# A change to a kernel

A Trainium2 kernel in raw Bass. Each change is traced through the code before it is run; then its result is given, and at the end why.

## The inputs

From the reference program:

~~~python
kernel_name = 'mk_vit_tower_d1_tok_img256_r4_cb7ea9'
~~~

The reference program's inputs, by name, type and shape:

~~~text
x: float32 [4, 64, 128, 64]
L0_tok_W: float32 [64, 1152]
L0_attn_wq: float32 [64, 64]
L0_attn_wk: float32 [64, 64]
L0_attn_wv: float32 [64, 64]
L0_attn_wa: float32 [64, 128]
L0_attn_wg: float32 [64, 64]
L0_attn_wo: float32 [64, 64]
L0_attn_gn_weight: float32 [64]
L0_attn_gn_bias: float32 [64]
L0_attn_bias: float32 [64]
L0_ffn_gate_w: float32 [64, 8]
L0_ffn_gate_b: float32 [8]
L0_ffn_W1: float32 [8, 64, 128]
L0_ffn_b1: float32 [8, 128]
L0_ffn_W2: float32 [8, 128, 64]
L0_ffn_b2: float32 [8, 64]
~~~

## The kernel

This version passes the check below.

~~~python
from contextlib import ExitStack
import concourse.bass as bass
from concourse import mybir
ALU = mybir.AluOpType
ACT = mybir.ActivationFunctionType
F32 = mybir.dt.float32
F32R = mybir.dt.float32r
BF16 = mybir.dt.bfloat16
AX_X = mybir.AxisListType.X
B, C, T, V = 4, 64, 128, 64
WIN, HOP = 16, 8
NF = WIN // 2 + 1
G = 2 * NF
NWIN = T // HOP
D = 64
E, H = 8, 128
EPS = 1e-5
P = 128
DLO = 4
DHI = D // DLO
NG = 8
NCH = 2 * B
CH = 512
PAIRS = E // 2
WARM = 9
RS = 2
def vit_layer(nc, x, W, wg, wo, gn_bias, attn_bias, gate_w, gate_b, W1, b1, W2, b2, dft, ident, center, rank, sel, out):
    ctx = ExitStack()
    with ctx:
        def sb(name, shape, dt=F32):
            return ctx.enter_context(nc.sbuf_tensor(name, shape, dt))
        def sem(name):
            return ctx.enter_context(nc.semaphore(name))
        x_sb = [[sb(f"x_{pair}_{par}", [P, NWIN + 1, 2, V]) for par in range(2)] for pair in range(2)]
        warm = sb("warm", [P, 512], BF16)
        w_rows = sb("w_rows", [DLO * G, DHI, 2, C])
        dft_sb = sb("dft_sb", [DLO * G, DLO * WIN])
        w_eff = sb("w_eff", [P, 2, 4, D])
        ident_sb = sb("ident_sb", [P, P])
        center_sb = sb("center_sb", [P, P])
        wg_bd = sb("wg_bd", [P, P])
        wgc_bd = sb("wgc_bd", [P, P])
        wo_bd = sb("wo_bd", [P, P])
        gnb = sb("gnb", [P, 1])
        bias_b = sb("bias_b", [P, D])
        gate_b_b = sb("gate_b_b", [P, E])
        rank_b = sb("rank_b", [P, E])
        gw_raw = sb("gw_raw", [P, E])
        gw_r = sb("gw_r", [P, RS * E], F32R)
        w1_raw = sb("w1_raw", [P, E, H])
        w1_hi = sb("w1_hi", [P, E, H], F32R)
        w1_lo = sb("w1_lo", [P, E, H], F32R)
        w2_sb = sb("w2_sb", [P, E, D])
        b1_sb = sb("b1_sb", [P, E])
        b2_sb = sb("b2_sb", [P, PAIRS])
        sel_f = sb("sel_f", [RS * E, PAIRS, P])
        sel_sb = sb("sel_sb", [P, PAIRS, P], F32R)
        expo = sb("expo", [P, NG])
        hT_sb = sb("hT_sb", [P, CH])
        h_sb = sb("h_sb", [P, NG, D])
        hb_sb = sb("hb_sb", [P, NG, D])
        g_sb = sb("g_sb", [P, NG * D])
        th_sb = sb("th_sb", [P, NG * D])
        s_sb = sb("s_sb", [P, NG * D])
        sT_sb = sb("sT_sb", [P, CH])
        st1 = sb("st1", [P, NG, 6])
        st2 = sb("st2", [P, NG, 6])
        sm1 = sb("sm1", [P, 6, NG])
        sm2 = sb("sm2", [P, 6, NG])
        h2_all = sb("h2_all", [P, NCH * 4, D])
        xc_sb = sb("xc_sb", [P, NG, D])
        xn_sb = sb("xn_sb", [P, NG, D])
        split_sb = sb("split_sb", [P, NG, RS, D])
        xT_all = sb("xT_all", [P, NCH * CH], F32R)
        lz = sb("lz", [P, 6, 2 * NG, E])
        lm = sb("lm", [P, 7, 2 * NG])
        cw = sb("cw", [P, 2 * NG, E])
        cw_sp = sb("cw_sp", [P, 2 * NG, RS, E])
        cwT_all = sb("cwT_all", [P, NCH * CH], F32R)
        act_sb = sb("act_sb", [P, 4, CH])
        cwb_sb = sb("cwb_sb", [P, 2, CH])
        yw_sb = sb("yw_sb", [P, 2, CH])
        acc_sb = sb("acc_sb", [P, CH])
        fin_sb = sb("fin_sb", [P, CH])
        y_sb = sb("y_sb", [P, 4, D])
        o_sb = sb("o_sb", [P, 4, D])
        bank = [ctx.enter_context(nc.psum_tensor(f"bank{i}", [P, 512], F32)) for i in range(8)]
        HT_PS, HP_PS, GP_PS, ST_PS, WO_PS, LG_PS = (bank[i] for i in (0, 1, 2, 3, 4, 7))
        XT_PS = [bank[5], bank[6]]
        A_EARLY, A_LATE = [bank[0], bank[1], bank[0], bank[1]], [bank[4], bank[5], bank[0], bank[1]]
        CB_PS, Y_PS, OT_EARLY, OT_LATE = bank[2], [bank[3], bank[6]], bank[4], bank[7]
        x_ld = [[sem(f"x_ld_{pair}_{par}") for par in range(2)] for pair in range(2)]
        w_ld, id_ld, wg_ld, wo_ld, vec_ld, w1_ld, w2_ld, sel_ld = (
            sem(n) for n in "w_ld id_ld wg_ld wo_ld vec_ld w1_ld w2_ld sel_ld".split())
        warm_set, zeroed, w_twice = sem("warm_set"), sem("zeroed"), sem("w_twice")
        weff_mm, weff_ready, wgc_mm, wgc_ready = (sem(n) for n in "weff_mm weff_ready wgc_mm wgc_ready".split())
        wo_ready, gw_ready, w1_ready, sel_ready = (sem(n) for n in "wo_ready gw_ready w1_ready sel_ready".split())
        xa_used, tok_done, hT_ready, hp_done, hg_done, h_ready, var1, rstd1, g_ready, tanh_done = (
            sem(n) for n in "xa_used tok_done hT_ready hp_done hg_done h_ready var1 rstd1 g_ready tanh_done".split())
        s_ready, st_done, sT_ready, wo_done, hb_ready, h2_ready, var2, rstd2, xn_ready, xh_ready, xl_ready = (
            sem(n) for n in "s_ready st_done sT_ready wo_done hb_ready h2_ready var2 rstd2 xn_ready xh_ready xl_ready".split())
        xt_done, xT_ready, lg_done, z_ready, exp_done, cw_ready, ct_done, cwT_ready = (
            sem(n) for n in "xt_done xT_ready lg_done z_ready exp_done cw_ready ct_done cwT_ready".split())
        mm1_done, gelu_done, cb_done, cwb_ready, mm2_done, weighted, added, ot_done, y1_done, y_ready, out_st = (
            sem(n) for n in "mm1_done gelu_done cb_done cwb_ready mm2_done weighted added ot_done y1_done y_ready out_st".split())
        dve_step = sem("dve_step")
        def grp(ap):
            return ap.rearrange("p (j h d) -> p j h d", j=4, h=2)
        def is_first(c):
            return isinstance(c, int) and c == 0
        def move_w_eff(copy, half):
            rows = slice(64 * half, 64 * half + 64)
            for hop in range(2):
                p0 = HOP * hop + 4 * half
                for n, b in enumerate((HP_PS, GP_PS)):
                    src = b[rows, :].rearrange("c (h l p) -> c p l h", l=DLO, p=WIN)[:, p0:p0 + 4, :, :]
                    dst = w_eff[rows, hop, :, :].rearrange("c s (l m h) -> c s l m h", l=DLO, m=2)[:, :, :, n, :]
                    copy(dst, src).then_inc(weff_ready, 1)
        block = ctx.enter_context(nc.Block())
        @block.sync
        def _(sp):
            xv = x.rearrange("b c (m k s) v -> b c m k (s v)", k=4, s=2)
            wv = W.rearrange("(l h) (g c) -> l g h c", l=DLO, c=C)
            def load_x(b):
                for pair in range(2):
                    if b >= 2:
                        sp.wait_ge(tok_done if pair else xa_used, b - 1)
                    dst = x_sb[pair][b % 2]
                    for half in range(2):
                        rows = slice(64 * half, 64 * half + 64)
                        sp.dma_start(dst[rows, 0:NWIN, :, :].rearrange("c m s v -> c m (s v)"),
                                     xv[b, :, :, 2 * half + pair, :]).then_inc(x_ld[pair][b % 2], 16)
                        sp.dma_start(dst[rows, NWIN, :, :], x[b, :, T - 1:T, :].to_broadcast([C, 2, V])
                                     ).then_inc(x_ld[pair][b % 2], 16)
            for l in (0, 2):
                sp.dma_start(w_rows[G * l:G * l + G, :, 0, :], wv[l]).then_inc(w_ld, 16)
            load_x(0)
            load_x(1)
            for hi in range(2):
                sp.dma_start(w1_raw[64 * hi:64 * hi + 64, :, :], W1.rearrange("e d h -> d e h")).then_inc(w1_ld, 16)
            sp.dma_start(w2_sb[:, :, :], W2.rearrange("e h d -> h e d")).then_inc(w2_ld, 16)
            load_x(2)
            load_x(3)
            ov = out.rearrange("b (v h k j) d -> b h k v (j d)", h=2, k=2, j=4)
            with sp.Fori(0, B) as b:
                for hi in range(2):
                    sp.wait_ge(y_ready, 2 * b + hi + 1)
                    for j4 in range(2):
                        sp.dma_start(ov[b, hi, j4, :, :], o_sb[64 * j4:64 * j4 + 64, :, :].rearrange("v j d -> v (j d)")
                                     ).then_inc(out_st, 16)
            sp.wait_ge(out_st, 32 * NCH)
        @block.gpsimd
        def _(pool):
            for t in (wg_bd, wo_bd):
                nc.gpsimd.memset(t[:, :], 0.0).then_inc(zeroed, 1)
            nc.gpsimd.memset(expo[:, :], -0.5).then_inc(zeroed, 1)
            nc.gpsimd.memset(sel_sb[:, :, :].bitcast(F32), 0.0).then_inc(zeroed, 1)
            nc.gpsimd.memset(cwT_all[:, :].bitcast(F32), 0.0).then_inc(zeroed, 1)
            pool.wait_ge(zeroed, 3)
            pool.wait_ge(vec_ld, 16 * 8)
            def add_bias(b):
                pool.wait_ge(h_ready, b + 1)
                if b:
                    pool.wait_ge(h2_ready, b)
                nc.gpsimd.tensor_tensor(hb_sb[:, :, :], h_sb[:, :, :], bias_b[:, None, :].to_broadcast([P, NG, D]),
                                        ALU.add).then_inc(hb_ready, 1)
            def rsqrt(sm, ready, done, b):
                pool.wait_ge(ready, b + 1)
                nc.gpsimd.tensor_tensor(sm[:, 5, :], sm[:, 4, :], expo[:, :], ALU.pow).then_inc(done, 1)
            def low_part(b):
                pool.wait_ge(xn_ready, b + 1)
                pool.wait_ge(xh_ready, b + 1)
                nc.gpsimd.tensor_tensor(split_sb[:, :, 1, :], xn_sb[:, :, :], split_sb[:, :, 0, :], ALU.subtract
                                        ).then_inc(xl_ready, 1)
            def accumulate(c, k):
                pool.wait_ge(weighted, PAIRS * c + k + 1)
                dst = acc_sb if k < PAIRS - 1 else fin_sb
                if k > 1:
                    pool.wait_ge(added, 3 * c + k - 1)
                if k == PAIRS - 1 and not is_first(c):
                    pool.wait_ge(ot_done, c)
                nc.gpsimd.tensor_tensor(dst[:, :], yw_sb[:, k % 2, :], acc_sb[:, :], ALU.add).then_inc(added, 1)
            for b in range(3):
                rsqrt(sm1, var1, rstd1, b)
                if b:
                    rsqrt(sm2, var2, rstd2, b - 1)
                add_bias(b)
                if b:
                    low_part(b - 1)
            rsqrt(sm1, var1, rstd1, 3)
            rsqrt(sm2, var2, rstd2, 2)
            add_bias(3)
            low_part(2)
            accumulate(0, 1)
            accumulate(0, 2)
            rsqrt(sm2, var2, rstd2, 3)
            accumulate(0, 3)
            low_part(3)
            for c in range(1, 4):
                for k in range(1, PAIRS):
                    accumulate(c, k)
            with pool.Fori(4, NCH) as c:
                for k in range(1, PAIRS):
                    accumulate(c, k)
        @block.scalar
        def _(act):
            wv = W.rearrange("(l h) (g c) -> l g h c", l=DLO, c=C)
            act.dma_start(dft_sb[:, :], dft).then_inc(w_ld, 16)
            for l in (1, 3):
                act.dma_start(w_rows[G * l:G * l + G, :, 0, :], wv[l]).then_inc(w_ld, 16)
            act.dma_start(center_sb[:, :], center).then_inc(wg_ld, 16)
            act.dma_start(ident_sb[:, :], ident).then_inc(id_ld, 16)
            act.wait_ge(zeroed, 3)
            for hi in range(2):
                act.dma_start(wg_bd[64 * hi:64 * hi + 64, 64 * hi:64 * hi + 64], wg).then_inc(wg_ld, 16)
            for hi in range(2):
                act.dma_start(wo_bd[64 * hi:64 * hi + 64, 64 * hi:64 * hi + 64], wo).then_inc(wo_ld, 16)
                act.dma_start(gnb[64 * hi:64 * hi + 64, :], gn_bias.rearrange("(d o) -> d o", o=1)).then_inc(wo_ld, 16)
            act.dma_start(bias_b[:, :], attn_bias.rearrange("(o d) -> o d", o=1).to_broadcast([P, D])).then_inc(vec_ld, 16)
            act.dma_start(gate_b_b[:, :], gate_b.rearrange("(o e) -> o e", o=1).to_broadcast([P, E])).then_inc(vec_ld, 16)
            act.dma_start(rank_b[:, :], rank.to_broadcast([P, E])).then_inc(vec_ld, 16)
            act.dma_start(b1_sb[:, :], b1.rearrange("e h -> h e"), allow_slow_non_contiguous=True).then_inc(vec_ld, 16)
            b2v = b2.rearrange("(k i) d -> i d k", i=2)
            for i in range(2):
                act.dma_start(gw_raw[64 * i:64 * i + 64, :], gate_w).then_inc(vec_ld, 16)
                act.dma_start(b2_sb[64 * i:64 * i + 64, :], b2v[i], allow_slow_non_contiguous=True).then_inc(vec_ld, 16)
            act.dma_start(sel_f[:, :, :], sel).then_inc(sel_ld, 16)
            act.wait_ge(weff_mm, 1)
            move_w_eff(nc.scalar.copy, 1)
            def evac_hT(b):
                act.wait_ge(tok_done, b + 1)
                if b:
                    act.wait_ge(hg_done, b)
                nc.scalar.activation(hT_sb[:, :], HT_PS[:, :], ACT.Copy).then_inc(hT_ready, 1)
            def evac_h(b):
                act.wait_ge(hp_done, b + 1)
                if b:
                    act.wait_ge(var1, b)
                    act.wait_ge(hb_ready, b)
                nc.scalar.activation(h_sb[:, :, :].rearrange("p g d -> p (g d)"), HP_PS[:, :], ACT.Copy).then_inc(h_ready, 1)
            def tanh(b):
                act.wait_ge(g_ready, b + 1)
                if b:
                    act.wait_ge(s_ready, b)
                nc.scalar.activation(th_sb[:, :], g_sb[:, :], ACT.Tanh, scale=0.5).then_inc(tanh_done, 1)
            def evac_sT(b):
                act.wait_ge(st_done, b + 1)
                if b:
                    act.wait_ge(wo_done, b)
                nc.scalar.activation(sT_sb[:, :], (WO_PS if b == 3 else ST_PS)[:, :], ACT.Copy).then_inc(sT_ready, 1)
            def high_part(b):
                act.wait_ge(xn_ready, b + 1)
                if b:
                    act.wait_ge(xt_done, 2 * b)
                nc.scalar.activation(split_sb[:, :, 0, :].bitcast(F32R), xn_sb[:, :, :], ACT.Copy).then_inc(xh_ready, 1)
            def evac_xT(b, half):
                act.wait_ge(xt_done, 2 * b + half + 1)
                c = 2 * b + half
                nc.scalar.activation(xT_all[:, c * CH:(c + 1) * CH], XT_PS[0 if b >= 2 else half][:, :], ACT.Copy
                                     ).then_inc(xT_ready, 1)
            def exp(g0, n, count):
                act.wait_ge(z_ready, count)
                nc.scalar.activation(lz[:, 2, g0:g0 + n, :], lz[:, 1, g0:g0 + n, :], ACT.Exp).then_inc(exp_done, 1)
            def evac_cwT(c):
                act.wait_ge(ct_done, c + 1)
                if c == 0:
                    act.wait_ge(zeroed, 5)
                nc.scalar.activation(cwT_all[0:RS * E, c * CH:(c + 1) * CH], XT_PS[0][0:RS * E, :], ACT.Copy
                                     ).then_inc(cwT_ready, 1)
            def moe(c, k, A):
                p = PAIRS * c + k
                for i in range(2):
                    e = 2 * k + i
                    act.wait_ge(mm1_done, E * c + e + 1)
                    if i == 0 and not (is_first(c) and k < 2):
                        act.wait_ge(mm2_done, p - 1)
                    nc.scalar.activation(act_sb[:, e % 4, :], A[e % 4][:, :], ACT.Gelu, bias=b1_sb[:, e:e + 1]
                                         ).then_inc(gelu_done, 1)
                act.wait_ge(cb_done, p + 1)
                if not (is_first(c) and k < 2):
                    act.wait_ge(weighted, p - 1)
                nc.scalar.activation(cwb_sb[:, k % 2, :], CB_PS[:, :], ACT.Copy).then_inc(cwb_ready, 1)
            evac_hT(0)
            for b in range(3):
                evac_h(b)
                tanh(b)
                if b:
                    high_part(b - 1)
                evac_hT(b + 1)
                evac_sT(b)
                if b == 2:
                    exp(0, NG, 1)
                if b:
                    evac_xT(b - 1, 0)
                    evac_xT(b - 1, 1)
            evac_h(3)
            exp(NG, NG, 2)
            evac_cwT(0)
            evac_cwT(1)
            moe(0, 0, A_EARLY)
            tanh(3)
            moe(0, 1, A_EARLY)
            evac_sT(3)
            moe(0, 2, A_EARLY)
            high_part(2)
            moe(0, 3, A_EARLY)
            evac_xT(2, 0)
            moe(1, 0, A_EARLY)
            evac_xT(2, 1)
            moe(1, 1, A_EARLY)
            evac_cwT(2)
            evac_cwT(3)
            high_part(3)
            moe(1, 2, A_EARLY)
            evac_xT(3, 0)
            moe(1, 3, A_EARLY)
            evac_xT(3, 1)
            moe(2, 0, A_EARLY)
            moe(2, 1, A_EARLY)
            exp(0, 2 * NG, 3)
            moe(2, 2, A_EARLY)
            moe(2, 3, A_EARLY)
            for k in range(PAIRS):
                moe(3, k, A_EARLY)
            for c in range(4, NCH):
                evac_cwT(c)
            with act.Fori(4, NCH) as c:
                for k in range(PAIRS):
                    moe(c, k, A_LATE)
        @block.vector
        def _(dve):
            steps = [0]
            def link(ins):
                steps[0] += 1
                ins.then_inc(dve_step, 1)
                dve.wait_ge(dve_step, steps[0])
            nc.vector.memset(warm[:, :], 0.0).then_inc(warm_set, 1)
            dve.wait_ge(w_ld, 16 * (DLO + 1))
            nc.vector.tensor_copy(w_rows[:, :, 1, :], w_rows[:, :, 0, :]).then_inc(w_twice, 1)
            dve.wait_ge(weff_mm, 1)
            move_w_eff(nc.vector.tensor_copy, 0)
            dve.wait_ge(wgc_mm, 1)
            nc.vector.tensor_copy(wgc_bd[:, :], ST_PS[:, 0:P]).then_inc(wgc_ready, 1)
            dve.wait_ge(wo_ld, 16 * 4)
            nc.vector.tensor_scalar(wo_bd[:, :], wo_bd[:, :], gnb[:, 0:1], 0.5, ALU.mult, ALU.mult).then_inc(wo_ready, 1)
            def prep_gate():
                dve.wait_ge(vec_ld, 16 * 8)
                link(nc.vector.tensor_copy(gw_r[:, 0:E], gw_raw[:, :]))
                nc.vector.tensor_tensor(gw_r[:, E:2 * E], gw_raw[:, :], gw_r[:, 0:E].bitcast(F32), ALU.subtract
                                        ).then_inc(gw_ready, 1)
            def prep_w1(part):
                es = slice(4 * part, 4 * part + 4)
                dve.wait_ge(w1_ld, 32)
                link(nc.vector.tensor_copy(w1_hi[:, es, :], w1_raw[:, es, :]))
                nc.vector.tensor_tensor(w1_lo[:, es, :], w1_raw[:, es, :], w1_hi[:, es, :].bitcast(F32), ALU.subtract
                                        ).then_inc(w1_ready, 1)
            def prep_sel():
                dve.wait_ge(sel_ld, 16)
                dve.wait_ge(zeroed, 4)
                nc.vector.tensor_copy(sel_sb[0:RS * E, :, :], sel_f[:, :, :]).then_inc(sel_ready, 1)
            def variance(src, st, sm, done, mean):
                for g in range(NG):
                    nc.vector.bn_stats(st[:, g, :], src[:, g, :]).then_inc(dve_step, 1)
                steps[0] += NG
                dve.wait_ge(dve_step, steps[0])
                me, m2e, mo, m2o = (st[:, :, k] for k in (1, 2, 4, 5))
                nc.vector.tensor_tensor(sm[:, 1, :], m2e, m2o, ALU.add).then_inc(dve_step, 1)
                if mean:
                    nc.vector.tensor_tensor(sm[:, 2, :], me, mo, ALU.add).then_inc(dve_step, 1)
                nc.vector.tensor_tensor(sm[:, 0, :], me, mo, ALU.subtract).then_inc(dve_step, 1)
                steps[0] += 3 if mean else 2
                dve.wait_ge(dve_step, steps[0])
                link(nc.vector.tensor_tensor(sm[:, 3, :], sm[:, 0, :], sm[:, 0, :], ALU.mult))
                link(nc.vector.scalar_tensor_tensor(sm[:, 0, :], sm[:, 3, :], D / 4.0, sm[:, 1, :], ALU.mult, ALU.add))
                nc.vector.tensor_scalar(sm[:, 4, :], sm[:, 0, :], 1.0 / D, EPS, ALU.mult, ALU.add).then_inc(done, 1)
                if mean:
                    nc.vector.tensor_scalar(sm[:, 3, :], sm[:, 2, :], 0.5, None, ALU.mult).then_inc(dve_step, 1)
                    steps[0] += 1
            def ln1_stats(b):
                dve.wait_ge(h_ready, b + 1)
                variance(h_sb, st1, sm1, var1, False)
            def scale_g(b):
                dve.wait_ge(rstd1, b + 1)
                dve.wait_ge(hg_done, b + 1)
                nc.vector.tensor_tensor(g_sb[:, :].rearrange("p (g d) -> p g d", g=NG),
                                        GP_PS[:, :].rearrange("p (g d) -> p g d", g=NG),
                                        sm1[:, 5, :, None].to_broadcast([P, NG, D]), ALU.mult).then_inc(g_ready, 1)
            def silu(b):
                dve.wait_ge(tanh_done, b + 1)
                if b:
                    dve.wait_ge(st_done, b)
                nc.vector.scalar_tensor_tensor(s_sb[:, :], th_sb[:, :], 1.0, g_sb[:, :], ALU.add, ALU.mult
                                               ).then_inc(s_ready, 1)
            def residual(b):
                dve.wait_ge(wo_done, b + 1)
                dve.wait_ge(hb_ready, b + 1)
                nc.vector.tensor_tensor(h2_all[:, 8 * b:8 * b + 8, :].rearrange("p (h j) d -> p j h d", h=2),
                                        grp(WO_PS[:, :]), grp(hb_sb[:, :, :].rearrange("p g d -> p (g d)")),
                                        ALU.add).then_inc(h2_ready, 1)
            def ln2_stats(b):
                dve.wait_ge(h2_ready, b + 1)
                variance(h2_all[:, 8 * b:8 * b + 8, :], st2, sm2, var2, True)
            def ln2_center(b):
                dve.wait_ge(dve_step, steps[0])
                link(nc.vector.tensor_tensor(xc_sb[:, :, :], h2_all[:, 8 * b:8 * b + 8, :],
                                             sm2[:, 3, :, None].to_broadcast([P, NG, D]), ALU.subtract))
            def ln2_scale(b):
                dve.wait_ge(rstd2, b + 1)
                if b:
                    dve.wait_ge(xh_ready, b)
                    dve.wait_ge(xl_ready, b)
                nc.vector.tensor_tensor(xn_sb[:, :, :], xc_sb[:, :, :], sm2[:, 5, :, None].to_broadcast([P, NG, D]),
                                        ALU.mult).then_inc(xn_ready, 1)
            def logits(g0, n, count):
                dve.wait_ge(lg_done, count)
                lg = LG_PS[:, 16 * g0:16 * (g0 + n)].rearrange("p (g k e) -> p g k e", g=n, k=2)
                gs, bc = slice(g0, g0 + n), [P, n, E]
                link(nc.vector.tensor_tensor(lz[:, 0, gs, :], lg[:, :, 0, :], gate_b_b[:, None, :].to_broadcast(bc), ALU.add))
                link(nc.vector.tensor_tensor(lz[:, 3, gs, :], lg[:, :, 1, :], lz[:, 0, gs, :], ALU.add))
                link(nc.vector.tensor_reduce(lm[:, 0, gs], lz[:, 3, gs, :], AX_X, ALU.max))
                nc.vector.tensor_tensor(lz[:, 1, gs, :], lz[:, 3, gs, :], lm[:, 0, gs, None].to_broadcast(bc),
                                        ALU.subtract).then_inc(z_ready, 1)
            def route_first(g0, n, count):
                gs, bc = slice(g0, g0 + n), [P, n, E]
                z, ex, key, hot1 = (lz[:, k, gs, :] for k in (1, 2, 3, 4))
                dve.wait_ge(z_ready, count)
                link(nc.vector.scalar_tensor_tensor(key, z, 0.0, rank_b[:, None, :].to_broadcast(bc), ALU.is_equal, ALU.mult))
                link(nc.vector.tensor_reduce(lm[:, 3, gs], key, AX_X, ALU.max))
                link(nc.vector.tensor_tensor(hot1, key, lm[:, 3, gs, None].to_broadcast(bc), ALU.is_equal))
                dve.wait_ge(exp_done, count)
                link(nc.vector.tensor_reduce(lm[:, 1, gs], ex, AX_X, ALU.add))
                link(nc.vector.reciprocal(lm[:, 2, gs], lm[:, 1, gs]))
            def route_second(g0, n):
                gs, bc = slice(g0, g0 + n), [P, n, E]
                ex, key, hot1, rest = (lz[:, k, gs, :] for k in (2, 3, 4, 5))
                link(nc.vector.scalar_tensor_tensor(rest, hot1, -2.0, ex, ALU.mult, ALU.add))
                link(nc.vector.tensor_reduce(lm[:, 4, gs], rest, AX_X, ALU.max))
                link(nc.vector.tensor_tensor(key, rest, lm[:, 4, gs, None].to_broadcast(bc), ALU.is_equal))
                link(nc.vector.tensor_tensor(key, key, rank_b[:, None, :].to_broadcast(bc), ALU.mult))
                link(nc.vector.tensor_reduce(lm[:, 5, gs], key, AX_X, ALU.max))
                link(nc.vector.tensor_tensor(rest, key, lm[:, 5, gs, None].to_broadcast(bc), ALU.is_equal))
            def route_weights(g0, n, ct):
                gs, bc = slice(g0, g0 + n), [P, n, E]
                ex, key, hot1, hot2 = (lz[:, k, gs, :] for k in (2, 3, 4, 5))
                link(nc.vector.tensor_tensor(key, hot1, hot2, ALU.add))
                link(nc.vector.tensor_tensor(key, ex, key, ALU.mult))
                link(nc.vector.tensor_tensor(cw[:, gs, :], key, lm[:, 2, gs, None].to_broadcast(bc), ALU.mult))
                if ct:
                    dve.wait_ge(ct_done, ct)
                link(nc.vector.tensor_copy(cw_sp[:, gs, 0, :].bitcast(F32R), cw[:, gs, :]))
                nc.vector.tensor_tensor(cw_sp[:, gs, 1, :], cw[:, gs, :], cw_sp[:, gs, 0, :], ALU.subtract
                                        ).then_inc(cw_ready, 1)
            def weigh(c, k):
                p = PAIRS * c + k
                dve.wait_ge(mm2_done, p + 1)
                dve.wait_ge(cwb_ready, p + 1)
                if k == 0:
                    if not is_first(c):
                        dve.wait_ge(added, 3 * c)
                elif not (is_first(c) and k < 3):
                    if k == 3:
                        dve.wait_ge(added, 3 * c + 1)
                    else:
                        dve.wait_ge(added, 3 * c)
                nc.vector.scalar_tensor_tensor((acc_sb[:, :] if k == 0 else yw_sb[:, k % 2, :]), Y_PS[k % 2][:, :],
                                               b2_sb[:, k:k + 1], cwb_sb[:, k % 2, :], ALU.add, ALU.mult
                                               ).then_inc(weighted, 1)
            def finish(c, OT_PS):
                dve.wait_ge(ot_done, c + 1)
                ot = OT_PS[:, :].rearrange("p (j k d) -> p j k d", j=4, k=2)
                nc.vector.tensor_tensor(y_sb[:, :, :], ot[:, :, 0, :], h2_all[:, bass.ts(c, 4), :], ALU.add
                                        ).then_inc(y1_done, 1)
                dve.wait_ge(y1_done, c + 1)
                if not is_first(c):
                    dve.wait_ge(out_st, 32 * c)
                nc.vector.tensor_tensor(o_sb[:, :, :], ot[:, :, 1, :], y_sb[:, :, :], ALU.add).then_inc(y_ready, 1)
            for b in range(3):
                ln1_stats(b)
                if b:
                    residual(b - 1)
                    ln2_stats(b - 1)
                scale_g(b)
                if b:
                    ln2_center(b - 1)
                else:
                    prep_gate()
                silu(b)
                if b:
                    ln2_scale(b - 1)
                if b < 2:
                    prep_w1(b)
                else:
                    prep_sel()
                    logits(0, NG, 1)
                    route_first(0, NG, 1)
                    route_second(0, NG)
                    route_weights(0, NG, 0)
            logits(NG, NG, 2)
            ln1_stats(3)
            residual(2)
            scale_g(3)
            ln2_stats(2)
            weigh(0, 0)
            silu(3)
            ln2_center(2)
            weigh(0, 1)
            ln2_scale(2)
            route_first(NG, NG, 2)
            weigh(0, 2)
            residual(3)
            route_second(NG, NG)
            weigh(0, 3)
            route_weights(NG, NG, 2)
            ln2_stats(3)
            weigh(1, 0)
            ln2_center(3)
            ln2_scale(3)
            weigh(1, 1)
            weigh(1, 2)
            finish(0, OT_EARLY)
            weigh(1, 3)
            weigh(2, 0)
            logits(0, 2 * NG, 4)
            weigh(2, 1)
            route_first(0, 2 * NG, 3)
            weigh(2, 2)
            finish(1, OT_EARLY)
            route_second(0, 2 * NG)
            weigh(2, 3)
            route_weights(0, 2 * NG, 4)
            weigh(3, 0)
            weigh(3, 1)
            weigh(3, 2)
            finish(2, OT_EARLY)
            weigh(3, 3)
            with dve.Fori(4, NCH) as c:
                weigh(c, 0)
                weigh(c, 1)
                weigh(c, 2)
                finish(c - 1, OT_LATE)
                weigh(c, 3)
            finish(NCH - 1, OT_LATE)
        @block.tensor
        def _(pe):
            mm = nc.tensor.matmul
            pe.wait_ge(warm_set, 1)
            for n in range(WARM):
                mm(bank[7][:, :], warm[:, 0:P], warm[:, :], start=True, stop=True, skip_group_check=True)
            pe.wait_ge(w_ld, 16 * (DLO + 1))
            pe.wait_ge(w_twice, 1)
            for h in range(DHI):
                ins = mm((HP_PS, GP_PS)[h // 8][:, 64 * (h % 8):64 * (h % 8) + 64],
                         w_rows[:, h, :, :].rearrange("k r c -> k (r c)"), dft_sb[:, :],
                         start=h % 8 == 0, stop=h % 8 == 7, skip_group_check=True)
            ins.then_inc(weff_mm, 1)
            pe.wait_ge(wg_ld, 16 * 3)
            mm(ST_PS[:, 0:P], center_sb[:, :], wg_bd[:, :], start=True, stop=True).then_inc(wgc_mm, 1)
            def tokenize(b):
                for pair in range(2):
                    pe.wait_ge(x_ld[pair][b % 2], 64 * (b // 2 + 1))
                    if pair == 0 and b:
                        pe.wait_ge(hT_ready, b)
                    for s in range(2):
                        for hop in range(2):
                            for hi in range(2):
                                first, last = (pair, s, hop) == (0, 0, 0), (pair, s, hop) == (1, 1, 1)
                                blk = 8 * hi + hop
                                win = x_sb[pair][b % 2][:, blk:blk + 8, s, :].rearrange("k (a j) v -> k j a v", a=2)
                                ins = mm(HT_PS[64 * hi:64 * hi + 64, :], w_eff[:, hop, 2 * pair + s, :], win,
                                         start=first, stop=last)
                    ins.then_inc(tok_done if pair else xa_used, 1)
            def h_and_gate(b):
                pe.wait_ge(hT_ready, b + 1)
                if b:
                    pe.wait_ge(h_ready, b)
                    pe.wait_ge(g_ready, b)
                for jj in range(4):
                    ins = nc.tensor.transpose(HP_PS[:, P * jj:P * jj + P], hT_sb[:, P * jj:P * jj + P], ident_sb[:, :])
                ins.then_inc(hp_done, 1)
                for jj in range(4):
                    ins = mm(GP_PS[:, P * jj:P * jj + P], hT_sb[:, P * jj:P * jj + P], wgc_bd[:, :],
                             start=jj == 0, stop=jj == 3, skip_group_check=True)
                ins.then_inc(hg_done, 1)
            def transpose_s(b):
                pe.wait_ge(s_ready, b + 1)
                if b:
                    pe.wait_ge(sT_ready, b)
                if b == 3:
                    pe.wait_ge(h2_ready, 3)
                for jj in range(4):
                    ins = nc.tensor.transpose((WO_PS if b == 3 else ST_PS)[:, P * jj:P * jj + P],
                                              s_sb[:, P * jj:P * jj + P], ident_sb[:, :])
                ins.then_inc(st_done, 1)
            def project_o(b):
                pe.wait_ge(sT_ready, b + 1)
                if b:
                    pe.wait_ge(h2_ready, b)
                for jj in range(4):
                    ins = mm(WO_PS[:, P * jj:P * jj + P], sT_sb[:, P * jj:P * jj + P], wo_bd[:, :],
                             start=jj == 0, stop=jj == 3, skip_group_check=True)
                ins.then_inc(wo_done, 1)
            def transpose_x(b, half):
                pe.wait_ge(xl_ready, b + 1)
                pe.wait_ge(xh_ready, b + 1)
                if b >= 2:
                    pe.wait_ge(xT_ready, 2 * b + half)
                    pe.wait_ge(cwT_ready, 2 if b == 2 else 4)
                elif b:
                    pe.wait_ge(xT_ready, half + 1)
                for j in range(4):
                    ins = nc.tensor.transpose(XT_PS[0 if b >= 2 else half][:, P * j:P * j + P],
                                              split_sb[:, 4 * half + j, :, :].rearrange("p k d -> p (k d)"), ident_sb[:, :])
                ins.then_inc(xt_done, 1)
            def gate_logits(b):
                pe.wait_ge(xT_ready, 2 * b + 2)
                if b:
                    pe.wait_ge(z_ready, min(b, 2))
                for g in range(NG):
                    t, o = (NG * b + g) * P, 16 * (NG * (b % 2) + g)
                    ins = mm(LG_PS[:, o:o + 16], xT_all[:, t:t + P], gw_r[:, :],
                             start=g == 0, stop=g == NG - 1, skip_group_check=True)
                ins.then_inc(lg_done, 1)
            def transpose_cw(c):
                pe.wait_ge(cw_ready, min(c // 2, 2) + 1)
                pe.wait_ge(xT_ready, (4, 4, 6, 6, 8, 8, 8, 8)[c])
                if c:
                    pe.wait_ge(cwT_ready, c)
                g0 = (0, 4, 8, 12, 0, 4, 8, 12)[c]
                for j in range(4):
                    ins = nc.tensor.transpose(XT_PS[0][0:RS * E, P * j:P * j + P],
                                              cw_sp[:, g0 + j, :, :].rearrange("p k e -> p (k e)"), ident_sb[:, :])
                ins.then_inc(ct_done, 1)
            def hidden(c, e, A):
                n = E * c + e
                if is_first(c) and e < 2:
                    if e == 0:
                        pe.wait_ge(hT_ready, B)
                        pe.wait_ge(h_ready, B)
                        pe.wait_ge(w1_ready, 2)
                else:
                    pe.wait_ge(gelu_done, n - (1 if A is A_EARLY else 3))
                if A is A_LATE and e == 0:
                    pe.wait_ge(y_ready, 3)
                    pe.wait_ge(cwT_ready, NCH)
                xs = xT_all[:, bass.ts(c, CH)]
                mm(A[e % 4][:, :], w1_hi[:, e, :], xs, start=True, stop=False)
                mm(A[e % 4][:, :], w1_lo[:, e, :], xs, start=False, stop=True).then_inc(mm1_done, 1)
            def broadcast(c, k):
                p = PAIRS * c + k
                if is_first(c) and k == 0:
                    pe.wait_ge(g_ready, B)
                    pe.wait_ge(sel_ready, 1)
                    pe.wait_ge(cwT_ready, 2)
                else:
                    pe.wait_ge(cwb_ready, p)
                mm(CB_PS[:, :], sel_sb[:, k, :], cwT_all[:, bass.ts(c, CH)], start=True, stop=True).then_inc(cb_done, 1)
            def project_pair(c, k):
                p = PAIRS * c + k
                if is_first(c) and k < 2:
                    if k == 0:
                        pe.wait_ge(w2_ld, 16)
                        pe.wait_ge(sT_ready, 3)
                        pe.wait_ge(xT_ready, 4)
                else:
                    pe.wait_ge(weighted, p - 1)
                pe.wait_ge(gelu_done, 2 * p + 2)
                for i in range(2):
                    e = 2 * k + i
                    ins = mm(Y_PS[k % 2][64 * i:64 * i + 64, :], w2_sb[:, e, :], act_sb[:, e % 4, :], start=True, stop=True)
                ins.then_inc(mm2_done, 1)
            def transpose_out(c, OT_PS):
                pe.wait_ge(added, 3 * c + 3)
                if is_first(c):
                    pe.wait_ge(h2_ready, B)
                else:
                    pe.wait_ge(y_ready, c)
                if OT_PS is OT_LATE:
                    pe.wait_ge(z_ready, 3)
                for jj in range(4):
                    ins = nc.tensor.transpose(OT_PS[:, P * jj:P * jj + P], fin_sb[:, P * jj:P * jj + P], ident_sb[:, :])
                ins.then_inc(ot_done, 1)
            def moe(c, k, A):
                hidden(c, 2 * k, A)
                hidden(c, 2 * k + 1, A)
                broadcast(c, k)
                if k:
                    project_pair(c, k - 1)
                elif not is_first(c):
                    project_pair(c - 1, PAIRS - 1)
            pe.wait_ge(weff_ready, 8)
            tokenize(0)
            pe.wait_ge(wgc_ready, 1)
            pe.wait_ge(id_ld, 16)
            for b in range(3):
                h_and_gate(b)
                tokenize(b + 1)
                if b == 0:
                    pe.wait_ge(wo_ready, 1)
                transpose_s(b)
                if b:
                    transpose_x(b - 1, 0)
                    transpose_x(b - 1, 1)
                project_o(b)
                if b == 1:
                    pe.wait_ge(gw_ready, 1)
                if b:
                    gate_logits(b - 1)
            h_and_gate(3)
            transpose_cw(0)
            transpose_cw(1)
            moe(0, 0, A_EARLY)
            moe(0, 1, A_EARLY)
            transpose_s(3)
            moe(0, 2, A_EARLY)
            project_o(3)
            moe(0, 3, A_EARLY)
            transpose_x(2, 0)
            moe(1, 0, A_EARLY)
            transpose_x(2, 1)
            moe(1, 1, A_EARLY)
            gate_logits(2)
            transpose_cw(2)
            transpose_cw(3)
            moe(1, 2, A_EARLY)
            transpose_out(0, OT_EARLY)
            transpose_x(3, 0)
            moe(1, 3, A_EARLY)
            transpose_x(3, 1)
            moe(2, 0, A_EARLY)
            gate_logits(3)
            moe(2, 1, A_EARLY)
            moe(2, 2, A_EARLY)
            transpose_out(1, OT_EARLY)
            moe(2, 3, A_EARLY)
            moe(3, 0, A_EARLY)
            moe(3, 1, A_EARLY)
            moe(3, 2, A_EARLY)
            transpose_out(2, OT_EARLY)
            moe(3, 3, A_EARLY)
            for c in range(4, NCH):
                transpose_cw(c)
            with pe.Fori(4, NCH) as c:
                moe(c, 0, A_LATE)
                moe(c, 1, A_LATE)
                moe(c, 2, A_LATE)
                transpose_out(c - 1, OT_LATE)
                moe(c, 3, A_LATE)
            project_pair(NCH - 1, PAIRS - 1)
            transpose_out(NCH - 1, OT_LATE)
_INS = {"x": "x", "W": "L0_tok_W", "wg": "L0_attn_wg", "wo": "L0_attn_wo", "gn_bias": "L0_attn_gn_bias",
        "attn_bias": "L0_attn_bias", "gate_w": "L0_ffn_gate_w", "gate_b": "L0_ffn_gate_b", "W1": "L0_ffn_W1",
        "b1": "L0_ffn_b1", "W2": "L0_ffn_W2", "b2": "L0_ffn_b2"}
def _constants(np):
    f, p = np.arange(NF)[:, None], np.arange(WIN)[None, :]
    angle = 2.0 * np.pi * ((f * p) % WIN) / WIN
    table = np.concatenate([np.cos(angle), -np.sin(angle)]) / np.sqrt(WIN)
    half = np.eye(2)
    return {
        "dft": np.kron(np.eye(DLO), table).astype(np.float32),
        "ident": np.eye(P, dtype=np.float32),
        "center": np.kron(half, np.eye(D) - 1.0 / D).astype(np.float32),
        "rank": (E - np.arange(E, dtype=np.float32))[None, :],
        "sel": np.tile(np.repeat(np.eye(E, dtype=np.float32), D, axis=1).reshape(E, PAIRS, P), (RS, 1, 1)),
    }
def kernel(**inputs):
    import numpy as np
    import concourse.bacc as bacc
    from concourse.bass_utils import run_bass_kernel_spmd
    nc = bacc.Bacc("TRN2", target_bir_lowering=False, num_devices=1)
    data = {k: np.ascontiguousarray(inputs[v]) for k, v in _INS.items()}
    data.update(_constants(np))
    arrays, args = {}, {}
    for name, a in data.items():
        arrays[f"in_{name}"] = a
        args[name] = nc.dram_tensor(f"in_{name}", a.shape, mybir.dt.from_np(a.dtype), kind="ExternalInput").ap()
    out = nc.dram_tensor("out", (B, V * NWIN, D), F32, kind="ExternalOutput").ap()
    vit_layer(nc, out=out, **args)
    r = run_bass_kernel_spmd(nc, [arrays], core_ids=[0])
    return r.results[0]["out"]
~~~

## The check

Each version is built for the chip and then run in the instruction-level simulator with its race detector on. The run must end, and the outputs must be finite and agree with the reference within bounds. A version can fail by a data race, a semaphore race, a deadlock, NaN or inf, wrong values, a read of memory that it has not written, or a refusal by the build. The simulator fills memory that was never written with NaN and refuses most reads of bytes that still belong to an earlier tile. The race detector takes semaphore waits and drains, with what follows from them, as order. Queue order serves between TensorE's matmuls and transposes, except in the row-tile case below; on another engine it does not order a compute instruction's write after an earlier compute instruction's read, whatever the distance. It also counts as data races, when nothing orders them, two engines on one PSUM bank and 32-partition quadrant, reads included; two matmuls from different row tiles of one tiling mode into one bank and quadrant; and two Pool instructions in which different Q7 cores both read or both write the same 16 partitions, the cores being counted from each operand's start partition. A wait on an engine's compute instruction covers its earlier compute instructions. Most reads of SBUF or PSUM bytes last written under another tensor's name are refused, padding included.

## Change 1, to the kernel above

~~~diff
--- before.py
+++ after.py
@@ -31,7 +31,7 @@
             return ctx.enter_context(nc.sbuf_tensor(name, shape, dt))
         def sem(name):
             return ctx.enter_context(nc.semaphore(name))
-        x_sb = [[sb(f"x_{pair}_{par}", [P, NWIN + 1, 2, V]) for par in range(2)] for pair in range(2)]
+        x_sb = [sb(f"x_{par}", [P, NWIN + 1, 4, V]) for par in range(2)]
         warm = sb("warm", [P, 512], BF16)
         w_rows = sb("w_rows", [DLO * G, DHI, 2, C])
         dft_sb = sb("dft_sb", [DLO * G, DLO * WIN])
@@ -89,14 +89,15 @@
         XT_PS = [bank[5], bank[6]]
         A_EARLY, A_LATE = [bank[0], bank[1], bank[0], bank[1]], [bank[4], bank[5], bank[0], bank[1]]
         CB_PS, Y_PS, OT_EARLY, OT_LATE = bank[2], [bank[3], bank[6]], bank[4], bank[7]
-        x_ld = [[sem(f"x_ld_{pair}_{par}") for par in range(2)] for pair in range(2)]
+        x_first = sem("x_first")
+        x_ld = [sem(f"x_ld_{par}") for par in range(2)]
         w_ld, id_ld, wg_ld, wo_ld, vec_ld, w1_ld, w2_ld, sel_ld = (
             sem(n) for n in "w_ld id_ld wg_ld wo_ld vec_ld w1_ld w2_ld sel_ld".split())
         warm_set, zeroed, w_twice = sem("warm_set"), sem("zeroed"), sem("w_twice")
         weff_mm, weff_ready, wgc_mm, wgc_ready = (sem(n) for n in "weff_mm weff_ready wgc_mm wgc_ready".split())
         wo_ready, gw_ready, w1_ready, sel_ready = (sem(n) for n in "wo_ready gw_ready w1_ready sel_ready".split())
-        xa_used, tok_done, hT_ready, hp_done, hg_done, h_ready, var1, rstd1, g_ready, tanh_done = (
-            sem(n) for n in "xa_used tok_done hT_ready hp_done hg_done h_ready var1 rstd1 g_ready tanh_done".split())
+        tok_done, hT_ready, hp_done, hg_done, h_ready, var1, rstd1, g_ready, tanh_done = (
+            sem(n) for n in "tok_done hT_ready hp_done hg_done h_ready var1 rstd1 g_ready tanh_done".split())
         s_ready, st_done, sT_ready, wo_done, hb_ready, h2_ready, var2, rstd2, xn_ready, xh_ready, xl_ready = (
             sem(n) for n in "s_ready st_done sT_ready wo_done hb_ready h2_ready var2 rstd2 xn_ready xh_ready xl_ready".split())
         xt_done, xT_ready, lg_done, z_ready, exp_done, cw_ready, ct_done, cwT_ready = (
@@ -119,28 +120,40 @@
         block = ctx.enter_context(nc.Block())
         @block.sync
         def _(sp):
-            xv = x.rearrange("b c (m k s) v -> b c m k (s v)", k=4, s=2)
-            wv = W.rearrange("(l h) (g c) -> l g h c", l=DLO, c=C)
-            def load_x(b):
-                for pair in range(2):
-                    if b >= 2:
-                        sp.wait_ge(tok_done if pair else xa_used, b - 1)
-                    dst = x_sb[pair][b % 2]
-                    for half in range(2):
-                        rows = slice(64 * half, 64 * half + 64)
-                        sp.dma_start(dst[rows, 0:NWIN, :, :].rearrange("c m s v -> c m (s v)"),
-                                     xv[b, :, :, 2 * half + pair, :]).then_inc(x_ld[pair][b % 2], 16)
-                        sp.dma_start(dst[rows, NWIN, :, :], x[b, :, T - 1:T, :].to_broadcast([C, 2, V])
-                                     ).then_inc(x_ld[pair][b % 2], 16)
-            for l in (0, 2):
-                sp.dma_start(w_rows[G * l:G * l + G, :, 0, :], wv[l]).then_inc(w_ld, 16)
-            load_x(0)
-            load_x(1)
+            xv = x.rearrange("b c (m h s) v -> b h c m s v", h=2, s=4)
+            def load_edge(b, done):
+                for half in range(2):
+                    sp.dma_start(x_sb[b % 2][64 * half:64 * half + 64, NWIN, :, :],
+                                 x[b, :, T - 1:T, :].to_broadcast([C, 4, V])).then_inc(done, 16)
+            def load_x(b, steps, done):
+                for half in range(2):
+                    sp.dma_start(x_sb[b % 2][64 * half:64 * half + 64, 0:NWIN, steps, :], xv[b, half, :, :, steps, :]
+                                 ).then_inc(done, 16)
+            load_x(0, slice(0, 2), x_first)
+            load_edge(0, x_first)
+            load_x(0, slice(2, 4), x_ld[0])
+            for hi in range(2):
+                sp.dma_start(wo_bd[64 * hi:64 * hi + 64, 64 * hi:64 * hi + 64], wo).then_inc(wo_ld, 16)
+                sp.dma_start(gnb[64 * hi:64 * hi + 64, :], gn_bias.rearrange("(d o) -> d o", o=1)).then_inc(wo_ld, 16)
+            load_x(1, slice(0, 4), x_ld[1])
+            load_edge(1, x_ld[1])
+            sp.dma_start(bias_b[:, :], attn_bias.rearrange("(o d) -> o d", o=1).to_broadcast([P, D])).then_inc(vec_ld, 16)
+            sp.dma_start(gate_b_b[:, :], gate_b.rearrange("(o e) -> o e", o=1).to_broadcast([P, E])).then_inc(vec_ld, 16)
+            sp.dma_start(rank_b[:, :], rank.to_broadcast([P, E])).then_inc(vec_ld, 16)
+            sp.dma_start(b1_sb[:, :], b1.rearrange("e h -> h e"), allow_slow_non_contiguous=True).then_inc(vec_ld, 16)
+            b2v = b2.rearrange("(k i) d -> i d k", i=2)
+            for i in range(2):
+                sp.dma_start(gw_raw[64 * i:64 * i + 64, :], gate_w).then_inc(vec_ld, 16)
+                sp.dma_start(b2_sb[64 * i:64 * i + 64, :], b2v[i], allow_slow_non_contiguous=True).then_inc(vec_ld, 16)
             for hi in range(2):
                 sp.dma_start(w1_raw[64 * hi:64 * hi + 64, :, :], W1.rearrange("e d h -> d e h")).then_inc(w1_ld, 16)
-            sp.dma_start(w2_sb[:, :, :], W2.rearrange("e h d -> h e d")).then_inc(w2_ld, 16)
-            load_x(2)
-            load_x(3)
+            for b in (2, 3):
+                sp.wait_ge(tok_done, b - 1)
+                load_x(b, slice(0, 4), x_ld[b % 2])
+                load_edge(b, x_ld[b % 2])
+                if b == 2:
+                    sp.dma_start(sel_f[:, :, :], sel).then_inc(sel_ld, 16)
+                    sp.dma_start(w2_sb[:, :, :], W2.rearrange("e h d -> h e d")).then_inc(w2_ld, 16)
             ov = out.rearrange("b (v h k j) d -> b h k v (j d)", h=2, k=2, j=4)
             with sp.Fori(0, B) as b:
                 for hi in range(2):
@@ -204,27 +217,15 @@
                     accumulate(c, k)
         @block.scalar
         def _(act):
+            act.dma_start(dft_sb[:, :], dft).then_inc(w_ld, 16)
             wv = W.rearrange("(l h) (g c) -> l g h c", l=DLO, c=C)
-            act.dma_start(dft_sb[:, :], dft).then_inc(w_ld, 16)
-            for l in (1, 3):
+            for l in range(DLO):
                 act.dma_start(w_rows[G * l:G * l + G, :, 0, :], wv[l]).then_inc(w_ld, 16)
             act.dma_start(center_sb[:, :], center).then_inc(wg_ld, 16)
-            act.dma_start(ident_sb[:, :], ident).then_inc(id_ld, 16)
             act.wait_ge(zeroed, 3)
             for hi in range(2):
                 act.dma_start(wg_bd[64 * hi:64 * hi + 64, 64 * hi:64 * hi + 64], wg).then_inc(wg_ld, 16)
-            for hi in range(2):
-                act.dma_start(wo_bd[64 * hi:64 * hi + 64, 64 * hi:64 * hi + 64], wo).then_inc(wo_ld, 16)
-                act.dma_start(gnb[64 * hi:64 * hi + 64, :], gn_bias.rearrange("(d o) -> d o", o=1)).then_inc(wo_ld, 16)
-            act.dma_start(bias_b[:, :], attn_bias.rearrange("(o d) -> o d", o=1).to_broadcast([P, D])).then_inc(vec_ld, 16)
-            act.dma_start(gate_b_b[:, :], gate_b.rearrange("(o e) -> o e", o=1).to_broadcast([P, E])).then_inc(vec_ld, 16)
-            act.dma_start(rank_b[:, :], rank.to_broadcast([P, E])).then_inc(vec_ld, 16)
-            act.dma_start(b1_sb[:, :], b1.rearrange("e h -> h e"), allow_slow_non_contiguous=True).then_inc(vec_ld, 16)
-            b2v = b2.rearrange("(k i) d -> i d k", i=2)
-            for i in range(2):
-                act.dma_start(gw_raw[64 * i:64 * i + 64, :], gate_w).then_inc(vec_ld, 16)
-                act.dma_start(b2_sb[64 * i:64 * i + 64, :], b2v[i], allow_slow_non_contiguous=True).then_inc(vec_ld, 16)
-            act.dma_start(sel_f[:, :, :], sel).then_inc(sel_ld, 16)
+            act.dma_start(ident_sb[:, :], ident).then_inc(id_ld, 16)
             act.wait_ge(weff_mm, 1)
             move_w_eff(nc.scalar.copy, 1)
             def evac_hT(b):
@@ -556,19 +557,21 @@
             pe.wait_ge(wg_ld, 16 * 3)
             mm(ST_PS[:, 0:P], center_sb[:, :], wg_bd[:, :], start=True, stop=True).then_inc(wgc_mm, 1)
             def tokenize(b):
-                for pair in range(2):
-                    pe.wait_ge(x_ld[pair][b % 2], 64 * (b // 2 + 1))
-                    if pair == 0 and b:
-                        pe.wait_ge(hT_ready, b)
-                    for s in range(2):
-                        for hop in range(2):
-                            for hi in range(2):
-                                first, last = (pair, s, hop) == (0, 0, 0), (pair, s, hop) == (1, 1, 1)
-                                blk = 8 * hi + hop
-                                win = x_sb[pair][b % 2][:, blk:blk + 8, s, :].rearrange("k (a j) v -> k j a v", a=2)
-                                ins = mm(HT_PS[64 * hi:64 * hi + 64, :], w_eff[:, hop, 2 * pair + s, :], win,
-                                         start=first, stop=last)
-                    ins.then_inc(tok_done if pair else xa_used, 1)
+                if b == 0:
+                    pe.wait_ge(x_first, 16 * 4)
+                else:
+                    pe.wait_ge(x_ld[b % 2], (32, 64, 96, 128)[b])
+                    pe.wait_ge(hT_ready, b)
+                for s in range(4):
+                    if b == 0 and s == 2:
+                        pe.wait_ge(x_ld[0], 32)
+                    for hop in range(2):
+                        for hi in range(2):
+                            blk = 8 * hi + hop
+                            win = x_sb[b % 2][:, blk:blk + 8, s, :].rearrange("k (a j) v -> k j a v", a=2)
+                            ins = mm(HT_PS[64 * hi:64 * hi + 64, :], w_eff[:, hop, s, :], win,
+                                     start=(s, hop) == (0, 0), stop=(s, hop) == (3, 1))
+                ins.then_inc(tok_done, 1)
             def h_and_gate(b):
                 pe.wait_ge(hT_ready, b + 1)
                 if b:
~~~

### Trace

1. The hunks, in order.
 - Buffers: `x_sb` becomes two tensors `[P, NWIN + 1, 4, V]` instead of four `[P, NWIN + 1, 2, V]`.
 - Semaphores: `x_ld` becomes two, `x_first` is new, and `xa_used` goes.
 - SP block: it drops the `w_rows` loads and gains `wo_bd`, `gnb`, the `vec_ld` group and `sel_f`. `load_x` is split by step slices, and `load_edge` loads row 16.
 - ACT block: it loads all four `w_rows` pieces, loses the loads that moved to SP, and issues `ident_sb` after `wg_bd`.
 - `tokenize`: one loop over `s` in 0..3, reading `w_eff[:, hop, s, :]` into `HT_PS` (bank 0), with new wait values.

2. Space. The old form had 4 tensors of 17*2*64*4 = 8704 bytes per partition, 34816 in all. The new form has 2 tensors of 17*4*64*4 = 17408 bytes, again 34816. Nothing grows.

3. Does the new view pick the same rows of `x`? The old one was `"b c (m k s) v"` with k=4, s=2 and k = 2*half+pair, so t = 8m + 4*half + 2*pair + s. The new one is `"b c (m h s) v"` with h=2, s=4, so t = 8m + 4*half + s'. With s' = 2*pair + s these agree, and `w_eff[:, hop, s, :]` matches the old index `2 * pair + s`. Both DMA sides have shape (64, 16, 2 or 4, 64). Their partitions come from dim 0 with a step of one row, and V is contiguous.

4. The edge. `x_sb[b % 2][64 * half:64 * half + 64, NWIN, :, :]` is (64, 4, 64), and the source broadcast `[C, 4, V]` repeats the row at T-1. A DMA source may repeat. For hop 1, hi 1, `blk` is 9 and the window covers rows 9..16. Rows 0..15 come from `load_x` and row 16 from `load_edge`, so nothing is read unwritten, provided the waits cover them.

5. Do the wait counts match?
 - b=0: `x_first` gets 2 DMAs from `load_x(0, slice(0, 2), x_first)` and 2 from the edge, 64 in all, and PE waits for `16 * 4` = 64. Steps 2 and 3 add 32 to `x_ld[0]`, and PE waits for 32 at s == 2.
 - b=1: 4 DMAs make `x_ld[1]` 64, and the tuple gives 64.
 - b=2: `x_ld[0]` becomes 32 + 64 = 96, and the tuple gives 96.
 - b=3: `x_ld[1]` becomes 128, and the tuple gives 128.
 
 All are full totals, so no partial DMA count can satisfy one.

6. Can a later load's increments meet an earlier wait? The b=2 loads follow `sp.wait_ge(tok_done, b - 1)` with value 1. `tok_done` 1 comes from the last matmul of `tokenize(0)`, after PE passed `pe.wait_ge(x_ld[0], 32)`. The same wait orders the overwrite of `x_sb[0]` after its reads. For b=3 the value is 2, after `tokenize(1)`. That settles both the overwrites and the semaphore values.

7. `HT_PS` accumulation. `start` is true at (s, hop) = (0, 0) for each hi, so each 64-partition half (two quadrants) clears its own bits, and `stop` is at (3, 1). The order of the 8 accumulations per half is unchanged. For b > 0, `pe.wait_ge(hT_ready, b)` still precedes the first write.

8. ACT loads. `w_ld` receives `dft_sb` plus four pieces, 5*16 = 80, and DVE and PE wait for `16 * (DLO + 1)` = 80. `wg_ld` still gets 48 (`center_sb` plus two blocks). `ident_sb` is still waited for through `id_ld` before `h_and_gate(0)`. The `wg_bd` DMAs remain behind `act.wait_ge(zeroed, 3)`.

9. Which wait went with the moved `wo_bd` loads? In the old ACT block they stood after `act.wait_ge(zeroed, 3)`, so they were issued only after Pool's memsets. In the new SP block the lines before them are `load_x(0, slice(0, 2), x_first)`, `load_edge(0, x_first)` and `load_x(0, slice(2, 4), x_ld[0])`, none holding a wait. SP's first wait is `sp.wait_ge(tok_done, b - 1)`, later in the program. So `sp.dma_start(wo_bd[64 * hi:64 * hi + 64, 64 * hi:64 * hi + 64], wo)` is issued without waiting for `zeroed`.

10. Is the other side ordered after the DMA instead? Pool opens with `for t in (wg_bd, wo_bd): nc.gpsimd.memset(t[:, :], 0.0).then_inc(zeroed, 1)`. No wait precedes it; Pool's first waits come after all five memsets. The memset covers all 128x128 elements, including both 64x64 blocks that the DMAs write. Two writers touch the same bytes with no semaphore path either way. The Trainium skill's architecture overview says that the engines run in parallel and synchronize only through semaphores, so nothing else supplies the order. If the memset landed last it would also wipe `wo`.

11. Does a later line close it? DVE scales `wo_bd` after `dve.wait_ge(wo_ld, 16 * 4)`, which orders DVE after the DMAs. Its earlier wait on `wgc_mm` goes through PE's `wg_ld` wait to ACT's `zeroed` wait, so DVE also follows the memset. Both writers precede DVE, but that gives no order between them. The race stands.

12. Remaining moved loads. `gnb`, `bias_b`, `gate_b_b`, `rank_b`, `b1_sb`, `gw_raw` and `b2_sb` have no memset. `vec_ld` totals 3+1+4 = 8 DMAs = 128, as awaited. `sel_f` is not the zeroed buffer; `sel_sb` is, and `prep_sel` still waits for `zeroed` 4.

13. Could the new order hang? `sel_f` and `w2_sb` wait only for `tok_done` 1, needed first in `prep_sel` at b=2 and `project_pair(0, 0)`. `w1_raw` precedes SP's first wait. `tokenize(0)` needs `x_first`, `x_ld[0]` and `weff_ready`, none of which depends on that wait. No cycle appears.

14. Weighing. Indices, counts, shapes and space hold. The one fault is the unordered pair of writes to `wo_bd` at the start of the program, present on every schedule because no wait exists on either side. Even where timing leaves the right values, the race detector should report it before any output is compared. The forecast is a data race.

Verdict before the run: it fails with a data race (chance of passing: 4 in 100).

### Result

The version failed with a data race.

~~~text
RaceCondition: Single-core race (core 0)
WRITE(wo_bd) without proper synchronization with prior op WRITE(wo_bd) which is Pool instruction #6, but this WRITE is only synchronized with Pool instructions through #4. The current op is SDMA packets on HWDGE queue of SP (qSPDynamicHW) engines 0,1,2,3,4,5,6,7,8,9,10,11,12,13,14,15 (#6 on engine 0).
Prior Instruction I-127 :  PL Memset out=[dt.float32@wo_bd_set:[[128, 128], [1, 128]]] mode=Const constant=0  update:S[zeroed]++1
Current Instruction I-58 :  SP DMACopy out=[dt.float32@wo_bd_set:[[128, 64], [1, 64]]] in=[dt.float32@in_wo_set:[[64, 64], [1, 64]]] queue=qSPDynamicHW mode=Copy oob_is_err=True cce_op=AluOpType.bypass single_packet=False ant_dge_precooked=False  update:S[wo_ld]+=16
~~~

## Trying a fix

Step 9, with steps 10 and 11, already found this fault. Pool instruction #6 is I-127, the memset of `wo_bd`; I-58 is an SP load of `wo` into it, synchronized with Pool only through #4. SP must wait for `zeroed` before both `wo_bd` loads, as ACT did.

~~~diff
--- before.py
+++ after.py
@@ -133,4 +133,5 @@
             load_edge(0, x_first)
             load_x(0, slice(2, 4), x_ld[0])
+            sp.wait_ge(zeroed, 3)
             for hi in range(2):
                 sp.dma_start(wo_bd[64 * hi:64 * hi + 64, 64 * hi:64 * hi + 64], wo).then_inc(wo_ld, 16)
~~~

The wait covers Pool's first three memsets, `wo_bd` included, before either `wo` block is issued. The uncounted fourth and fifth increments follow the counted ones on Pool, and no wait precedes the memsets, so neither a semaphore race nor a deadlock should follow. The totals of `x_first`, `x_ld`, `wo_ld` and `vec_ld` stay unchanged, as does space. The remaining risk is a second race among the rearranged loads, though their waits appear complete. Chance of passing: 94 in 100.

The patched version passed the check.

The pass confirms that the wait orders both `wo_bd` loads after the memset, and that no second fault showed in the simulator; the patched version was not run on a chip. The patch cures the fault. Count 3 also takes in the memset of `expo`, where 2 would do, and SP's later loads now queue behind the wait. Placing the wait and the `wo_bd` loads after `load_edge(1, x_ld[1])` would free the b=1 loads.

## Why change 1 failed

The check takes semaphore waits and drains, with what follows from them, as order, so a Pool memset and an SP DMA that write the same bytes need such a path. The Trainium skill's architecture overview agrees: engines synchronize only through semaphores, and unsynced access to the same memory is a real hazard. Before the change, ACT's `act.wait_ge(zeroed, 3)` protected these loads. A chip is exposed too: if the memset lands last, the `wo` blocks become zero. Which lands last on a chip is not run.

The trace in hindsight. The forecast was right. Steps 9 and 10 decided it, and both hold: step 9 found the wait lost in the move, and step 10 found no path from the memset to the DMA. The counts hold on recount: `x_first` 64, `x_ld[0]` 32 then 96, `x_ld[1]` 64 then 128, `w_ld` 80, `vec_ld` 128. The patched version keeps the window, edge, load-count and queue-order lines of steps 3 to 8, 12 and 13, so its pass settles those doubts for the simulator.

To carry over. When a DMA moves to another engine's queue, list the waits that stood before it on the old queue. For each that ordered the DMA against another access to the same bytes, such as another engine's clearing of the buffer, check that the new place still gives that order, by a wait on the new queue or by a path through other waits. A wait that guarded nothing for this DMA, and whose order no engine takes through the DMA's completion, as with `zeroed` and `bias_b`, need not follow it.
